# A change to a kernel

A Trainium2 kernel in raw Bass. Each change is traced through the code before it is run; then its result is given, and at the end why.

## The inputs

The reference program's inputs, by name, type and shape:

~~~text
L0_attn_a_x: float32 [8, 512, 256]
L0_attn_a_Wq: float32 [512, 256]
L0_attn_a_Wkv_down: float32 [64, 256]
L0_attn_a_Wk_up: float32 [512, 64]
L0_attn_a_Wv_up: float32 [512, 64]
L0_attn_a_Wo: float32 [256, 512]
L0_attn_b_w_qkv: float32 [256, 768]
L0_attn_b_b_qkv: float32 [768]
L0_attn_b_w_out: float32 [256, 256]
L0_attn_b_b_out: float32 [256]
L0_ffn_wqkv: float32 [2, 256, 1536]
L0_ffn_q_scale: float32 [2, 64]
L0_ffn_k_scale: float32 [2, 64]
L0_ffn_wo: float32 [2, 512, 256]
L0_ffn_ln_g: float32 [2, 256]
L0_ffn_ln_b: float32 [2, 256]
L0_ffn_w1: float32 [2, 256, 1364]
L0_ffn_b1: float32 [2, 1364]
L0_ffn_w2: float32 [2, 682, 256]
L0_ffn_b2: float32 [2, 256]
~~~

## The kernel

This version passes the check below. Parts that the changes do not touch are left out, as marked.

~~~python
from contextlib import ExitStack
import numpy as np
import concourse.bass as bass
from concourse import mybir
F32 = mybir.dt.float32
ALU = mybir.AluOpType
ACT = mybir.ActivationFunctionType
AX = mybir.AxisListType.X
P = 128
SEQS, TOKENS, DIM = 8, 512, 256
TILES = TOKENS // P
FC = DIM // P
HEADS, HD = 8, 64
INNER = HEADS * HD
PAIRS = HEADS // 2
RANK = 64
BHEADS, BHD, BROW = 16, 16, 32
GROUPS = BHEADS * BROW // P
HID = int(DIM * 4 * 2 / 3)
HC = -(-HID // P)
HLAST = HID - (HC - 1) * P
GATE_AT = 64
WLAST = GATE_AT + HLAST
UP = 2 * (HC - 1) * P + 2 * WLAST
DEPTH = 2
WINDOW = 128
EPS_LN, EPS_B = 1e-5, 1e-6
DEN_MIN, DEN_MAX = 1e-12, 2.0 ** 62
MASKED = -1e30
LOW = 3e38
EXP_TABLES = "natural_log_exp_and_others"
PLAN = [("a", 0), ("f", 0), ("f", 1), ("b", 0), ("f", 0), ("f", 1)]
UNITS = len(PLAN) * SEQS
A_PAIRS = 1
B_TILES = [(1, 0), (2,), (3,)]
BSTEPS = BHEADS // 2 * len(B_TILES)
def b_blocks(i):
    out, at = [], 0
    for t in B_TILES[i % 3]:
        out.append((t, at, P * (t + 1)))
        at += P * (t + 1)
    return out
def b_width(i):
    return sum(n for _, _, n in b_blocks(i))
B_TURNS = [([(0, 0), (1, 0)], [(0, 1), (0, 2), (1, 1), (1, 2)]),
           ([(0, 0), (0, 1), (1, 0), (1, 1)], [(0, 2), (1, 2)]),
           ([(0, 0), (0, 1), (1, 0), (1, 1)], [(0, 3), (1, 3), (0, 2), (1, 2)])]
B_OWN = [4, 2, 2]
UP_G = [(0, 1), (2, 3), (4,)]
DOWN_TILES = [0, 2, 1, 3]
UP_H = [(HC - 1, 0), (1, 2), (3, 4)]
LAST_ROWS = [slice(0, HLAST), slice(GATE_AT, WLAST)]
def up_at(kind, m):
    if m == HC - 1:
        return 2 * (HC - 1) * P, WLAST
    return m * P + ((HC - 1) * P if kind == "up_g" else 0), P
def turned_to(i, k, block):
    for half in range(2):
        if (k, block) in B_TURNS[i % 3][half]:
            return 512 * half + P * B_TURNS[i % 3][half].index((k, block))
def tile_part(k, t):
    return k // 2 * 4 + 2 * t + k % 2
def stage_of(u):
    return PLAN[u // SEQS][0]
def depth_of(u):
    return PLAN[u // SEQS][1]
STEPS = {"a": 2 * HEADS, "f": HEADS, "b": BSTEPS}
PER_OUT = {"a": 4, "f": 2, "b": 6}
ATT = [(u, k) for u in range(UNITS) for k in range(STEPS[stage_of(u)])]
FIRST_B = [stage for stage, _ in PLAN].index("b") * SEQS
def early(u, k):
    return u == FIRST_B and k < 3
def early_group(u, k):
    return u == FIRST_B and k < 6
RINGS = {"a": (6, 4), "f": (4, 2), "b": (4, 2)}
def ring_slots():
    slots, before, last = {}, {}, {}
    for n, (u, k) in enumerate(ATT):
        n_prob, n_pt = RINGS[stage_of(u)]
        if early(u, k):
            n_prob = 2
        names = {"prob": f"prob{n % n_prob}", "st": f"st{n % 4}", "pt": f"pt{n % n_pt}"}
        slots[u, k] = names
        before[u, k] = {kind: last.get(name) for kind, name in names.items()}
        for name in names.values():
            last[name] = (u, k)
    return slots, before
SLOTS, BEFORE = ring_slots()
ENGINE = {}
# ... lines 90 to 97 left out
B_COST = {"bclip": (0.08, 0.262), "bnum": (0.1, 0.21), "bguess": (0.15, 0.475), "bclose": (0.1, 0.277), "bmul": (0.45, 0.525),
          "exp": (0.64, 0.24), "mix": (0.05, 0.305)}
def cost(kind, u, i):
# ... lines 101 to 114 left out
        "pt_a": {"a": 0.59, "f": 0.57}, "pt_b": {"a": 0.65, "f": 0.5}}
    if kind in by_stage:
        return by_stage[kind][st]
    if kind in ("up_g", "gate") and i == 2:
        return {"up_g": 1.78, "gate": 0.7}[kind]
    if kind == "down":
        return 2.9 if i % 2 else 2.3
    flat = {"xt": 0.95, "qk": 3.7, "vv": 3.7, "spread": 0.93, "aq": 3.6, "lat": 2.9, "fold_q": 2.5, "fold_o": 2.5, "fold_q_c": 1.03, "fold_o_c": 1.23, "bqkv": 3.3,
            "bk": 0.65, "bq": 0.62, "proj": 1.72, "xt2": 1.0, "up_g": 3.55, "up_h": 3.55, "down": 2.85, "sel": 2.5, "fan": 0.62,
            "xt_c": 1.12, "raw": 1.9, "v_c": 1.0, "q_c": 0.57, "aq_c": 0.95, "av_c": 0.4, "bsq": 0.82,
            "bk_c": 0.5, "bq_c": 0.5, "out": 0.53, "olog": 1.12, "out_b": 0.62, "osum": 1.2,
            "gelu": 5.6, "bn_h": 1.9, "nrm_h": 1.4, "cos": 1.25, "ss": 1.65, "join": 2.8, "k_c": 0.6, "ak_c": 0.65,
            "row": 0.85, "bss": 0.6, "res": 1.2,
# ... lines 128 to 131 left out
LANDING = {"load_in": 9.0, "load_sel": 3.0, "load_out": 6.0, "load_rot": 6.0, "load_up": 12.0, "kept": 5.0, "moved": 3.2, "dup_a": 2.6, "dup_b": 2.6, "back_in": 4.0}
def paired(u, k):
    return (u, k if stage_of(u) == "b" else k | 1)
def normed_before(u):
    return max([v for v in range(u) if stage_of(v) != "f" or depth_of(v) == 0], default=-1)
def parts_of(u):
    st, n, b = stage_of(u), u // SEQS, u % SEQS
    steps, out = STEPS[st], []
    final = (lambda k, i=0: (k, u, i))
    def put(kind, i, due, *follows):
        out.append((kind, i, due, [f for f in follows if f is not None]))
    def made():
        if n == 0:
            return None
        if PLAN[n - 1][0] != "f":
            return ("res", u - SEQS, 0)
        return ("back" if PLAN[n - 1][1] == DEPTH - 1 else "res2", u - SEQS, 0)
    def used(v):
        return ("mix", v, STEPS[stage_of(v)] - 1) if v >= 0 else None
    h = u - 1.0
    if b == 0:
        old = u - 1
        put("load_in", 0, h, *([] if n == 0 else [("qk", old, 3), ("vv", old, 1)] if PLAN[n - 1][0] == "f" else
# ... lines 155 to 226 left out
        at = u + k / steps
        turned = [("turn_a", *old["prob"]), ("turn_b", *old["prob"])] if old["prob"] else []
# ... lines 229 to 289 left out
        per = PER_OUT[st]
# ... lines 291 to 310 left out
    after = lambda late: u + .9 if u == FIRST_B - 1 else u + 1 + late
# ... lines 312 to 323 left out
    put("gelu", 0, after(.5), final("gate", HC // 2 - 1), final("up_h", 0))
    for i in range(HC // 2):
        put("up_h", i, after(.6 + .1 * i), final("xt2_c"), final("gate", HC // 2 - 1))
        put("hid", i, after(.6 + .1 * i), final("up_h", i), final("gelu"))
    for i in range(TILES):
        put("down", i, after(.9), final("hid", HC // 2 - 1), ("load_up", n * SEQS, 0))
    put("res2", 0, after(.95), final("down", 3), final("bias"))
    if depth_of(u) == DEPTH - 1:
        put("back_in", 0, after(.3), final("xt2"), ("back", u - 1, 0), ("kept", u - SEQS, 0))
        put("back", 0, after(.95), final("res2"), final("back_in"))
        if u >= UNITS - SEQS:
            put("store", 0, u + 2, final("back"))
    return out
READERS = {"xt": ["xt_c"], "qk": ["raw"], "vv": ["v_c"], "spread": ["q_c", "k_c"], "aq": ["aq_c"], "lat": ["ak_c", "av_c"],
           "fold_q": ["fold_q_c"], "fold_o": ["fold_o_c"], "bqkv": ["row"], "bk": ["bk_c"], "bq": ["bq_c"], "bden": ["bclip"],
           "bdot": ["bnum"], "score": ["low", "exp"], "turn_a": ["pt_a"], "turn_b": ["pt_b"], "sel": ["olog", "osum"], "fan": ["out_b"], "xt2": ["xt2_c"],
           "up_g": ["gate"], "up_h": ["hid"], "proj": ["res"], "down": ["res2"]}
def holder_of(part):
    kind, u, i = part
    if kind == "turn_b" and stage_of(u) == "b":
        return ("turn_a", u, i)
    return (kind, u, 0) if kind in ("proj", "down") else part
NARROW = ("bk", "bq", "turn_a", "turn_b", "sel", "fan")
BANKS = 7
def rooms(part):
    kind, u, i = part
    st = stage_of(u)
    pairs, single = [(f"wide{k}", (2 * k, 2 * k + 1)) for k in range(3)], (f"bank{BANKS - 1}", (BANKS - 1,))
    if st == "a" and kind in ("score", "turn_a", "turn_b"):
        return [single] + [(f"bank{k}", (k,)) for k in range(A_PAIRS * 2, BANKS - 1)]
    if kind in NARROW and not (kind == "turn_a" and st == "b"):
        return [single]
    return pairs[:A_PAIRS] if st == "a" else pairs
def readers_of(part):
    kind, u, i = part
    last = [(r, u, 0 if kind in ("proj", "down") else i) for r in READERS[kind]]
    if kind == "turn_a" and stage_of(u) == "b":
        last.append(("pt_b", u, i))
    if kind == "score" and stage_of(u) == "f":
        last.remove(("exp", u, i))
    return last
HOP = 0.2
PATIENCE = 0.3
# ... lines 367 to 375 left out
    end, place, before = {}, {}, {}
# ... lines 377 to 451 left out
ORDER, PLACE, HELD, QUEUES = ordered()
NTH = {part: k + 1 for kind in QUEUES for k, part in enumerate(QUEUES[kind])}
def nth(kind, u, i=0):
    return NTH.get((kind, u, i), 0)
def local_span(t):
    return slice(256 * t + (P if t == 0 else 0), 256 * (t + 1))
class Gate:
    def __init__(self, eng):
        self.eng, self.seen = eng, {}
    def wait_ge(self, sem, value):
        if value > self.seen.get(id(sem), 0):
            self.seen[id(sem)] = value
            self.eng.wait_ge(sem, value)
class Signals:
    pass
SEMS = ("const zero bn_h var_h rstd_h nrm_h xt xt_c qk raw sq sin cos ss clip rn add join spread q_c k_c vv v_c "
        "load_fold fold_q fold_q_c fold_o fold_o_c aq aq_c lat ak_c av_c bqkv row bsq bv bss brow bk bk_c bq bq_c bias_b "
        "score bden bdot low inv exp wt wt_b bclip bnum bln bguess bclose binv bmul turn_a turn_b neg pt_a pt_b mix sel fan out olog oexp osum out_b load_sel "
        "proj res moved bn_f bn_f2 var_f rstd_f nrm_f bias xt2 xt2_c up_g gate gelu up_h hid down res2 back_in back store "
        "load_in load_out load_small load_up load_down load_rot dup_a dup_b rot pad_v pad_out pad_down").split()
def build(nc, d):
    stack = ExitStack()
    with stack:
        def sb(name, *shape):
            return stack.enter_context(nc.sbuf_tensor(name, [P, *shape], F32))
        S = {name: stack.enter_context(nc.semaphore("s_" + name)) for name in SEMS}
        S_X = [stack.enter_context(nc.semaphore(f"s_x{b}")) for b in range(SEQS)]
        S_SAVED = [stack.enter_context(nc.semaphore(f"s_saved{b}")) for b in range(SEQS)]
        resid = sb("resid", SEQS, TILES, DIM)
        w_in = sb("w_in", 3072)
# ... lines 482 to 484 left out
        w_down = sb("w_down", HC, DIM)
# ... lines 486 to 490 left out
        ident = sb("ident", P)
        local_mask = sb("local_mask", 2 * P)
        causal_floor = sb("causal_floor", 5 * P)
        causal_keep = sb("causal_keep", P)
# ... lines 495 to 504 left out
        hid = sb("hid", HC, TOKENS)
        raw = [sb(f"raw{s}", 2 * INNER) for s in range(2)]
        sines = [sb(f"sines{s}", 2 * INNER) for s in range(2)]
        turned = [sb(f"turned{s}", 2 * INNER) for s in range(2)]
# ... lines 509 to 512 left out
        stat_f = sb("stat_f", 112)
        st = {f"st{i}": sb(f"st{i}", 16) for i in range(4)}
        over4 = lambda a: a.rearrange("p (g n) -> p g n", g=GROUPS)
        prob = {f"prob{i}": sb(f"prob{i}", 2 * TOKENS) for i in range(4)}
        prob_t = {f"pt{i}": sb(f"pt{i}", 2 * TOKENS) for i in range(2)}
        by_head = lambda a, n: a.rearrange("p (h n) -> p h n", n=n)
        fold_wq, fold_wo = ([by_head(a[0:HD, :], DIM) for a in two_of] for two_of in (raw, sines))
        fold_wk, fold_wv = (by_head(turned[1][0:HD, at:at + 512], RANK) for at in (0, 512))
        b_hid = hid[:, :, :].rearrange("p m n -> p (m n)")
        prob["prob4"], prob["prob5"] = b_hid[:, 0:1024], b_hid[:, 1024:2048]
        prob_t["pt2"], prob_t["pt3"] = b_hid[:, 2048:3072], x_2[:, 0:1024]
        b_den = [w_up_room[:, 0:768], w_up_room[:, 768:1536], w_up_room[:, 1536:2560]]
        b_inv = [x_2[:, 0:768], x_2[:, 768:1536], b_hid[:, 2048:3072]]
        q_half, k_half = w_up_room[:, 2560:3072], x_2[:, 1536:2048]
# ... lines 527 to 529 left out
        def rows_home(u, g):
            return early_rows if early_group(u, 6 * g) else [q_rows[g % 2], k_rows[g % 2], q_half, k_half]
        def close_home(u, i):
            pair = [prob["prob2"], prob["prob3"]] if early(u, i) else [a[(nth("bguess", u, i) - 1) % 3] for a in (b_den, b_inv)]
            return [a[:, 0:2 * b_width(i)] for a in pair]
        def close_free(gate, u, i):
            if early(u, i):
                gate.wait_ge(S["bmul"], nth("bmul", u, i) - 1)
                gate.wait_ge(S["turn_a"], nth("turn_a", u - 1, STEPS["f"] - 1))
                gate.wait_ge(S["turn_b"], nth("turn_b", u - 1, STEPS["f"] - 1))
            else:
                gate.wait_ge(S["bmul"], nth("bmul", u, i) - 3)
                if u == FIRST_B:
                    gate.wait_ge(S["down"], nth("down", u - 1, TILES - 1))
                    gate.wait_ge(S["up_h"], nth("up_h", u - 1, len(UP_H) - 1))
                    gate.wait_ge(S["back"], nth("back", u - 1))
# ... lines 546 to 550 left out
        wide = {f"wide{i}": stack.enter_context(nc.psum_tensor(f"wide{i}", [P, 1024], F32)) for i in range(3)}
        o_ps = stack.enter_context(nc.psum_tensor("o_ps", [P, 512], F32))
        turn_ps = stack.enter_context(nc.psum_tensor("turn_ps", [P, 512], F32))
# ... lines 554 to 557 left out
        def rows4(a, t, lo, n):
            return a[:, :, t * P:(t + 1) * P].rearrange("p g (h e) -> p g h e", e=BROW)[:, :, :, lo:lo + n]
        def load_count(n, of):
            per = {"load_in": {"a": 1, "f": 1, "b": 2}, "load_out": {"a": 0, "f": 1, "b": 5}}[of]
            return 16 * sum(per[PLAN[k][0]] for k in range(n + 1))
        def f_count(n):
            return sum(PLAN[k][0] == "f" for k in range(n + 1))
        def resid_ready(gate, u):
            n, b = u // SEQS, u % SEQS
            if n == 0:
                gate.wait_ge(S_X[b], 16)
            elif PLAN[n - 1][0] != "f":
                gate.wait_ge(S["res"], nth("res", u - SEQS))
            elif PLAN[n - 1][1] == DEPTH - 1:
                gate.wait_ge(S["back"], nth("back", u - SEQS))
            else:
                gate.wait_ge(S["res2"], nth("res2", u - SEQS))
        low_after, low_total = {}, 0
        for _, u, i in QUEUES["low"]:
            low_total += TILES if stage_of(u) == "f" else 1
            low_after[u, i] = low_total
        def low_count(u, i):
            return low_after[u, i]
        def psum_read(pe, part):
# ... lines 582 to 584 left out
            elif kind == "aq":
                pe.wait_ge(S["aq_c"], nth("aq_c", u, i))
            elif kind == "lat":
                pe.wait_ge(S["ak_c"], nth("ak_c", u))
                pe.wait_ge(S["av_c"], nth("av_c", u))
            elif kind == "fold_q":
                pe.wait_ge(S["fold_q_c"], 1)
            elif kind == "fold_o":
                pe.wait_ge(S["fold_o_c"], 1)
            elif kind == "bqkv":
                pe.wait_ge(S["row"], nth("row", u, i))
            elif kind == "qk":
                pe.wait_ge(S["sq"], nth("raw", u, i))
# ... lines 598 to 635 left out
        def prob_free(gate, u, i):
            if BEFORE[u, i]["prob"]:
                gate.wait_ge(S["turn_a"], nth("turn_a", *BEFORE[u, i]["prob"]))
                gate.wait_ge(S["turn_b"], nth("turn_b", *BEFORE[u, i]["prob"]))
        def st_free(gate, u, i):
            if BEFORE[u, i]["st"]:
                v, j = BEFORE[u, i]["st"]
                if stage_of(v) == "b":
                    gate.wait_ge(S["exp"], nth("exp", v, j))
                else:
                    gate.wait_ge(S["wt"], nth("wt", v, j))
                if stage_of(v) == "a":
                    gate.wait_ge(S["wt_b"], nth("inv", v, j))
        def pt_free(gate, u, i):
            if BEFORE[u, i]["pt"]:
                gate.wait_ge(S["mix"], nth("mix", *paired(*BEFORE[u, i]["pt"])))
        def att_done(gate, u):
            if u >= 0:
                gate.wait_ge(S["mix"], nth("mix", u, STEPS[stage_of(u)] - 1))
        def x_t_read(gate, u):
            if u < 0:
                return
            if stage_of(u) == "a":
                gate.wait_ge(S["aq"], nth("aq", u, 1))
                gate.wait_ge(S["lat"], nth("lat", u))
            elif stage_of(u) == "b":
                gate.wait_ge(S["bqkv"], nth("bqkv", u, TILES - 1))
            else:
                gate.wait_ge(S["qk"], nth("qk", u, TILES - 1))
                gate.wait_ge(S["vv"], nth("vv", u, 1))
        def rows_free(gate, u, g):
            if g >= 2:
                gate.wait_ge(S["bdot"], nth("bdot", u, 6 * (g - 1) - 1))
            elif u > 3 * SEQS:
                gate.wait_ge(S["bdot"], nth("bdot", u - 1, 6 * (g + 3) - 1))
            elif g == 0:
                gate.wait_ge(S["join"], nth("join", u - 1, TILES - 1))
            else:
                gate.wait_ge(S["down"], nth("down", u - 1, TILES - 1))
        def heads(a):
            return a.rearrange("p (h e) -> p h e", e=HD)
        def halves(a):
            return a.rearrange("p (h u e) -> p h u e", u=2, e=HD // 2)
        def b_rows(i):
            return [slice(k * b_width(i) + at, k * b_width(i) + at + n) for k in range(2) for t, at, n in b_blocks(i)]
        def blocks(a):
            return a.rearrange("p (c n) -> p c n", n=P)
        def two(a, n):
            return a.rearrange("p (k n) -> p k n", k=2)[:, :, n]
        block = stack.enter_context(nc.Block())
        @block.tensor
        def tensor_program(eng):
            pe = Gate(eng)
            def mm(out, lhsT, rhs, start, stop):
                return eng.matmul(out, lhsT, rhs, start=start, stop=stop, skip_group_check=True)
            def tr(out, in_):
                return eng.transpose(out, in_, ident[:, :])
            pe.wait_ge(S["const"], 16 * 4)
            for part in ORDER["PE"]:
                kind, u, i = part
                s, n, b = u % 2, u // SEQS, u % SEQS
                ps = buffers.get(PLACE.get(part))
                for held in HELD.get(part, ()):
                    psum_read(pe, held)
# ... lines 700 to 735 left out
                elif kind == "aq":
                    pe.wait_ge(S["xt_c"], nth("xt_c", u))
                    pe.wait_ge(S["fold_q_c"], 1)
                    for k in range(2):
                        for c in range(FC):
                            at = c * INNER + (2 * i + k) * P
                            last = mm(ps[:, k * 512:(k + 1) * 512], w_in[:, at:at + P], x_t[:, c, 1:1 + TOKENS],
                                      c == 0, c == FC - 1)
                    last.then_inc(S["aq"], 1)
                elif kind == "lat":
                    pe.wait_ge(S["xt_c"], nth("xt_c", u))
# ... lines 747 to 750 left out
                    for t in range(TILES):
                        for c in range(FC):
                            at = 1024 + c * 2 * RANK
                            last = mm(ps[:, 512 + t * RANK:512 + (t + 1) * RANK], x_t[:, c, 1 + t * P:1 + (t + 1) * P],
                                      w_in[:, at:at + RANK], c == 0, c == FC - 1)
                    last.then_inc(S["lat"], 1)
                elif kind == "fold_q":
                    pe.wait_ge(S["load_fold"], 16 * 6)
                    for h in range(HEADS):
                        for c in range(FC):
                            at = c * INNER + h * HD
                            last = mm(ps[:, at:at + RANK], fold_wq[h // 4][:, h % 4, c * P:(c + 1) * P], fold_wk[:, h, :],
                                      True, True)
                    last.then_inc(S["fold_q"], 1)
                elif kind == "fold_o":
                    pe.wait_ge(S["load_fold"], 16 * 6)
                    for h in range(HEADS):
                        r, at = 64 * (h % 2), h // 2 * DIM
                        last = mm(ps[r:r + 64, at:at + DIM], fold_wv[:, h, :], fold_wo[h // 4][:, h % 4, :], True, True)
                    last.then_inc(S["fold_o"], 1)
                elif kind == "bqkv":
                    pe.wait_ge(S["xt_c"], nth("xt_c", u))
                    pe.wait_ge(S["load_in"], load_count(n, "load_in"))
                    for c in range(FC):
                        for lo, w in ((0, 512), (512, 256)):
                            at = c * 3 * DIM + lo
                            last = mm(ps[:, lo:lo + w], x_t[:, c, 1 + i * P:1 + (i + 1) * P], w_in[:, at:at + w],
                                      c == 0, c == FC - 1)
                    last.then_inc(S["bqkv"], 1)
                elif kind in ("bk", "bq"):
                    pe.wait_ge(S["brow"], nth("brow", u, TILES - 1))
                    src = (k_t if kind == "bk" else q_t)[s]
                    for t in range(TILES):
# ... lines 784 to 932 left out
                    last.then_inc(S[kind], 1)
                elif kind == "down":
                    pe.wait_ge(S["hid"], nth("hid", u, HC // 2 - 1))
                    pe.wait_ge(S["load_down"], 48 * f_count(n))
                    t = DOWN_TILES[i]
                    for m in range(HC - 1):
                        last = mm(ps[:, t * DIM:(t + 1) * DIM], hid[:, m, t * P:(t + 1) * P], w_down[:, m, :], m == 0, False)
                    if i % 2:
                        for t in DOWN_TILES[i - 1:i + 1]:
                            last = mm(ps[:, t * DIM:(t + 1) * DIM], hid[LAST_ROWS[t // 2], HC - 1, t * P:(t + 1) * P],
                                      w_down[LAST_ROWS[t // 2], HC - 1, :], False, True)
                    last.then_inc(S["down"], 1)
        @block.scalar
        def scalar_program(eng):
            act = Gate(eng)
            table = [None]
            def exp_tables():
                if table[0] != "exp":
                    table[0] = "exp"
                    eng.preload_act_table_set(EXP_TABLES)
            for part in ORDER["ACT"]:
# ... lines 954 to 956 left out
                if kind == "xt_c":
# ... lines 958 to 961 left out
                    eng.activation(x_t[:, 0, 1:1 + TOKENS], ps[:, 0:TOKENS], ACT.Copy)
                    eng.activation(x_t[:, 1, 1:1 + TOKENS], ps[:, TOKENS:2 * TOKENS], ACT.Copy).then_inc(S["xt_c"], 1)
                elif kind == "raw":
                    ps = wide[PLACE["qk", u, i]]
# ... lines 966 to 971 left out
                    act.wait_ge(S["bss"], nth("bss", u - 1, TILES - 1))
                    eng.activation(turned[(o - 1) % 2][:, :], ps[:, :], ACT.Square).then_inc(S["sq"], 1)
                elif kind == "v_c":
                    act.wait_ge(S["vv"], o)
                    att_done(act, u - 2)
                    eng.activation(v[s][:, 2 * i:2 * i + 2, :].rearrange("p t n -> p (t n)"),
                                   wide[PLACE["vv", u, i]][:, :], ACT.Copy).then_inc(S["v_c"], 1)
                elif kind == "q_c":
                    act.wait_ge(S["spread"], o)
# ... lines 981 to 984 left out
                elif kind == "aq_c":
                    act.wait_ge(S["aq"], o)
                    att_done(act, u - 2)
                    eng.activation(q_t[s][:, 2 * i:2 * i + 2, :].rearrange("p c n -> p (c n)"),
                                   wide[PLACE["aq", u, i]][:, :], ACT.Copy, scale=HD ** -0.5).then_inc(S["aq_c"], 1)
                elif kind == "av_c":
                    act.wait_ge(S["lat"], o)
                    att_done(act, u - 2)
                    eng.activation(v[s][:, 0, 0:TILES * RANK], wide[PLACE["lat", u, 0]][:, 512:512 + TILES * RANK], ACT.Copy
                                   ).then_inc(S["av_c"], 1)
                elif kind == "fold_q_c":
                    act.wait_ge(S["fold_q"], 1)
                    eng.activation(w_in[:, 0:FC * INNER], wide[PLACE["fold_q", u, 0]][:, :], ACT.Copy
                                   ).then_inc(S["fold_q_c"], 1)
                elif kind == "bsq":
                    act.wait_ge(S["row"], o)
                    act.wait_ge(S["bss"], o - 1)
                    act.wait_ge(S["spread"], nth("spread", u - 1, TILES - 1))
                    row = raw[(o - 1) % 2]
                    eng.activation(turned[1][:, 0:2 * DIM], row[:, 0:2 * DIM], ACT.Square).then_inc(S["bsq"], 1)
                    act.wait_ge(S["pad_v"], min(u - 3 * SEQS, 1) + 1)
                    att_done(act, u - 2)
                    eng.activation(v[s][:, i, :].rearrange("p (h e) -> p h e", e=BROW)[:, :, 0:BHD],
                                   row[:, 2 * DIM:3 * DIM].rearrange("p (h e) -> p h e", e=BHD), ACT.Copy
                                   ).then_inc(S["bv"], 1)
                elif kind == "bk_c":
                    act.wait_ge(S["bk"], o)
                    rows_free(act, u, i)
                    eng.activation(rows_home(u, i)[1], turn_ps[:, :], ACT.Copy).then_inc(S["bk_c"], 1)
                elif kind == "bq_c":
                    act.wait_ge(S["bq"], o)
                    rows_free(act, u, i)
                    eng.activation(rows_home(u, i)[0], turn_ps[:, :], ACT.Copy).then_inc(S["bq_c"], 1)
                elif kind == "bnum":
                    w = b_width(i)
# ... lines 1020 to 1093 left out
        def vector_program(eng):
            dve = Gate(eng)
            def eps_added(stat):
                var = stat[:, 64:64 + 2 * TILES].rearrange("p (t c) -> p t c", c=2)[:, :, 1]
                return eng.tensor_scalar(stat[:, 80:80 + TILES], var, EPS_LN, None, ALU.add)
            def normalised(dst, src, stat, t):
                return eng.tensor_scalar(dst, src, stat[:, 64 + 2 * t:65 + 2 * t], stat[:, 96 + t:97 + t],
                                         ALU.subtract, ALU.mult)
            for part in ORDER["DVE"]:
# ... lines 1103 to 1164 left out
                    eng.tensor_copy(k_t[s][:, 0, :], wide[PLACE["lat", u, 0]][:, 0:TOKENS]).then_inc(S["ak_c"], 1)
                elif kind == "fold_o_c":
                    dve.wait_ge(S["fold_o"], 1)
                    eng.tensor_copy(w_out[:, :], wide[PLACE["fold_o", u, 0]][:, :]).then_inc(S["fold_o_c"], 1)
                elif kind == "row":
                    row = raw[(o - 1) % 2]
                    dve.wait_ge(S["bqkv"], o)
                    dve.wait_ge(S["load_in"], load_count(n, "load_in"))
                    dve.wait_ge(S["brow"], o - 2)
                    dve.wait_ge(S["bv"], o - 2)
                    dve.wait_ge(S["sin"], nth("sin", u - 1, TILES - 1))
                    dve.wait_ge(S["cos"], nth("cos", u - 1, TILES - 1))
                    eng.tensor_tensor(row[:, 0:3 * DIM], wide[PLACE["bqkv", u, i]][:, 0:3 * DIM], qkv_bias, ALU.add
                                      ).then_inc(S["row"], 1)
                elif kind == "bss":
                    dve.wait_ge(S["bsq"], o)
                    dve.wait_ge(S["brow"], o - 2)
                    dve.wait_ge(S["rn"], nth("rn", u - 1, TILES - 1))
                    eng.tensor_reduce(ss[(o - 1) % 2][:, 0:2, :].rearrange("p z h -> p (z h)"),
                                      turned[1][:, 0:2 * DIM].rearrange("p (h e) -> p h e", e=BHD),
                                      AX, ALU.add).then_inc(S["bss"], 1)
                elif kind == "bclip":
                    w = b_width(i)
                    den, ps = close_home(u, i)[0], wide[PLACE["bden", u, i]]
                    dve.wait_ge(S["const"], 16 * 4)
                    dve.wait_ge(S["bden"], o)
                    close_free(dve, u, i)
                    at = P * (2, 1, 0)[i % 3]
                    eng.scalar_tensor_tensor(out=two(den, slice(0, w)), in0=two(ps[:, :], slice(0, w)), scalar=DEN_MAX,
                                             in1=causal_floor[:, at:at + w].unsqueeze(1).to_broadcast([P, 2, w]),
                                             op0=ALU.min, op1=ALU.max).then_inc(S["bclip"], 1)
# ... lines 1196 to 1210 left out
                        last = eng.tensor_tensor_reduce(pr[:, side], pr[:, side], inv[:, side], -1.0, -LOW, ALU.mult,
                                                        ALU.max, sm[:, 8 + c:9 + c])
                    last.then_inc(S["bmul"], 1)
                elif kind == "low" and stage_of(u) == "f":
                    pr, sm = prob[SLOTS[u, i]["prob"]], st[SLOTS[u, i]["st"]]
                    ps = wide[PLACE["score", u, i]]
                    dve.wait_ge(S["const"], 16 * 4)
                    dve.wait_ge(S["score"], nth("score", u, i))
                    prob_free(dve, u, i)
                    st_free(dve, u, i)
                    for t in range(TILES):
                        eng.tensor_tensor_reduce(pr[:, local_span(t)], ps[:, local_span(t)],
                                                 local_mask[:, P if t == 0 else 0:256], -1.0, LOW, ALU.add, ALU.min,
                                                 sm[:, t:t + 1]).then_inc(S["low"], 1)
                elif kind == "low" and stage_of(u) == "a":
# ... lines 1226 to 1228 left out
                    eng.tensor_reduce(st[SLOTS[u, step]["st"]][:, t:t + 1], buffers[PLACE["score", u, i]][:, :], AX, ALU.max,
                                      negate=True).then_inc(S["low"], 1)
                elif kind == "inv":
                    sm = st[SLOTS[u, i]["st"]]
# ... lines 1233 to 1315 left out
                elif kind == "hid":
# ... lines 1317 to 1319 left out
                    for k, m in enumerate(UP_H[i]):
# ... lines 1321 to 1323 left out
                        for rows, cols in parts:
                            last = eng.scalar_tensor_tensor(
                                out=hid[rows, m, cols], in0=ps[rows, 512 * k + cols.start:512 * k + cols.stop],
                                scalar=bias_up[rows, m:m + 1], in1=hid[rows, m, cols], op0=ALU.add, op1=ALU.mult)
                    last.then_inc(S["hid"], 1)
                elif kind == "res2":
                    dst = resid[:, b].rearrange("p t f -> p (t f)")
                    dve.wait_ge(S["down"], nth("down", u, TILES - 1))
                    dve.wait_ge(S["bias"], nth("bias", u))
                    eng.tensor_tensor(dst, wide[PLACE["down", u, 0]][:, :], dst, ALU.add).then_inc(S["res2"], 1)
        @block.gpsimd
        def gpsimd_program(eng):
            pool = Gate(eng)
            eng.memset(minus_half[:, :], -0.5)
            eng.memset(x_t[:, :, 0:1], 0.0).then_inc(S["zero"], 1)
            eng.memset(shifted[:, :, :], 0.0).then_inc(S["zero"], 1)
            pool.wait_ge(S["zero"], 2)
            for part in ORDER["POOL"]:
                kind, u, i = part
                s, n, b = u % 2, u // SEQS, u % SEQS
                o = NTH[part]
                if kind == "rstd_h":
                    pool.wait_ge(S["var_h"], o)
                    eng.tensor_tensor(stat_h[:, 96:96 + TILES], stat_h[:, 80:80 + TILES], minus_half[:, 0:TILES], ALU.pow
                                      ).then_inc(S["rstd_h"], 1)
                elif kind == "bias_b":
                    pool.wait_ge(S["nrm_h"], nth("nrm_h", u))
                    pool.wait_ge(S["load_out"], load_count(n, "load_out"))
                    eng.tensor_tensor(resid[:, b], resid[:, b], bias_row[:, :].unsqueeze(1).to_broadcast([P, TILES, DIM]),
                                      ALU.add).then_inc(S["bias_b"], 1)
                elif kind == "pad_v":
                    att_done(pool, u - 2)
# ... lines 1356 to 1393 left out
                elif kind == "brow":
# ... lines 1395 to 1403 left out
                    eng.tensor_scalar(rows4(k_t[s], i, BHD + 1, 1), one4(small[:, 1, :]), 1.0, 1.0, ALU.mult, ALU.mult
                                      ).then_inc(S["brow"], 1)
                elif kind == "wt":
                    pr, sm = prob[SLOTS[u, i]["prob"]], st[SLOTS[u, i]["st"]]
                    pool.wait_ge(S["inv"], o)
                    if stage_of(u) == "f":
                        for t in range(TILES):
# ... lines 1411 to 1415 left out
                elif kind == "rstd_f":
                    pool.wait_ge(S["var_f"], o)
                    eng.tensor_tensor(stat_f[:, 96:96 + TILES], stat_f[:, 80:80 + TILES], minus_half[:, 0:TILES], ALU.pow
                                      ).then_inc(S["rstd_f"], 1)
                elif kind == "bias":
                    pool.wait_ge(S["nrm_f"], TILES * o)
                    pool.wait_ge(S["load_small"], 16 * 9 * f_count(n))
                    eng.tensor_tensor(resid[:, b], resid[:, b], bias_row[:, :].unsqueeze(1).to_broadcast([P, TILES, DIM]),
                                      ALU.add).then_inc(S["bias"], 1)
                elif kind == "back":
                    dst = resid[:, b].rearrange("p t f -> p (t f)")
                    pool.wait_ge(S["back_in"], 16 * o)
                    pool.wait_ge(S["res2"], nth("res2", u))
                    eng.tensor_tensor(dst, dst, x_n2[:, :, :].rearrange("p t f -> p (t f)"), ALU.add
                                      ).then_inc(S["back"], 1)
        @block.sync
        def sync_program(eng):
            sp = Gate(eng)
            def dma(dst, src):
                return eng.dma_start(dst, src, allow_slow_non_contiguous=True)
            def over(a, c):
                return a.rearrange("p (c n) -> p c n", c=c)
            def rows_of(a):
                return a.rearrange("(c p) n -> p c n", p=P)
            dma(resid[:, 0], d["x"][0].rearrange("(t p) f -> p t f", p=P)).then_inc(S_X[0], 16)
            dma(ident[:, :], d["ident"]).then_inc(S["const"], 16)
            dma(local_mask[:, :], d["local_mask"]).then_inc(S["const"], 16)
            dma(causal_floor[:, :], d["causal_floor"]).then_inc(S["const"], 16)
            dma(causal_keep[:, :], d["causal_keep"]).then_inc(S["const"], 16)
            for part in ORDER["SP"]:
                kind, u, i = part
                n, b = u // SEQS, u % SEQS
                what, depth = PLAN[n]
                if kind == "load_in":
                    if n:
                        x_t_read(sp, u - 1)
                        if PLAN[n - 1][0] == "b":
                            sp.wait_ge(S["row"], nth("row", u - 1, TILES - 1))
                    if what == "a":
                        by_rows = lambda a: a.rearrange("(h e) n -> e h n", e=HD)
                        for k in range(2):
                            dma(fold_wq[k], by_rows(d["a_wq"][k * 256:k * 256 + 256])).then_inc(S["load_fold"], 16)
                        dma(fold_wk, by_rows(d["a_wk"])).then_inc(S["load_fold"], 16)
                        dma(over(w_in[:, 1024:1280], FC), rows_of(d["a_wd_t"])).then_inc(S["load_in"], 16)
                        dma(fold_wv, by_rows(d["a_wv"])).then_inc(S["load_fold"], 16)
                        for k in range(2):
                            dma(fold_wo[k], by_rows(d["a_wo_t"][k * 256:k * 256 + 256])).then_inc(S["load_fold"], 16)
                        for k in range(1, SEQS):
                            dma(resid[:, k], d["x"][k].rearrange("(t p) f -> p t f", p=P)).then_inc(S_X[k], 16)
                    elif what == "b":
                        dma(over(w_in[:, 0:FC * 3 * DIM], FC), rows_of(d["b_wqkv"])).then_inc(S["load_in"], 16)
                        dma(qkv_bias, d["b_bqkv"].unsqueeze(0).to_broadcast([P, 3 * DIM])).then_inc(S["load_in"], 16)
                    else:
                        dma(over(w_in[:, :], FC), rows_of(d["f_wqkv"][depth])).then_inc(S["load_in"], 16)
                elif kind == "load_sel":
                    sp.wait_ge(S["down"], nth("down", u - 1, TILES - 1))
                    dma(sum_rows, d["sum_rows"]).then_inc(S["load_sel"], 16)
                    dma(sum_fan, d["sum_fan"]).then_inc(S["load_sel"], 16)
                elif kind == "load_out":
                    if n:
                        sp.wait_ge(S["proj"], nth("proj", u - 1, TILES - 1))
                    if what == "b":
                        sp.wait_ge(S["pad_out"], nth("pad_out", u))
                        for j in range(4):
                            dma(over(w_out[32 * j:32 * j + BHD, :], GROUPS),
                                d["b_wout"].rearrange("(g j e) n -> j e g n", g=GROUPS, e=BHD)[j]
                                ).then_inc(S["load_out"], 16)
                        sp.wait_ge(S["bias"], nth("bias", u - 1))
                        dma(bias_row[:, :], d["b_bout"].unsqueeze(0).to_broadcast([P, DIM])).then_inc(S["load_out"], 16)
                    else:
                        dma(over(w_out[:, :], PAIRS), rows_of(d["f_wo"][depth])).then_inc(S["load_out"], 16)
                elif kind == "load_rot":
                    if PLAN[n - 1][0] != "a":
# ... lines 1489 to 1529 left out
                elif kind == "back_in":
                    sp.wait_ge(S["xt2"], nth("xt2", u))
                    sp.wait_ge(S["back"], o_before(part))
                    sp.wait_ge(S_SAVED[b], 16 if n < 3 else 32)
                    dma(x_n2[:, :, :].rearrange("p t f -> p (t f)"), d["kept"][b]).then_inc(S["back_in"], 16)
                elif kind in ("dup_a", "dup_b"):
                    half = 0 if kind == "dup_a" else 1
                    here, there = slice(64 * half, 64 * half + 64), slice(64 - 64 * half, 128 - 64 * half)
                    sp.wait_ge(S["bk_c"], nth("bk_c", u, i))
                    sp.wait_ge(S["bq_c"], nth("bq_c", u, i))
                    if i:
                        sp.wait_ge(S["bdot"], nth("bdot", u, 6 * (i - 1) + 3 * half + 2))
                    elif u > 3 * SEQS:
                        sp.wait_ge(S["bdot"], nth("bdot", u - 1, 18 + 3 * half + 2))
                    else:
                        sp.wait_ge(S["join"], nth("join", u - 1, TILES - 1))
                    if u == FIRST_B and i:
                        sp.wait_ge(S["down"], nth("down", u - 1, TILES - 1))
                        sp.wait_ge(S["back"], nth("back", u - 1))
                    q_in, k_in, q_out, k_out = rows_home(u, i)
                    dma(q_out[there, :], q_in[here, :]).then_inc(S[kind], 16)
                    dma(k_out[there, :], k_in[here, :]).then_inc(S[kind], 16)
                elif kind == "store":
                    sp.wait_ge(S["back"], nth("back", u))
                    dma(d["out"][b].rearrange("(t p) f -> p t f", p=P), resid[:, b]).then_inc(S["store"], 16)
            sp.wait_ge(S["store"], 16 * SEQS)
def o_before(part):
    return NTH[part] - 1
def constants():
    half = np.arange(0, HD, 2, dtype=np.float32)
# ... lines 1560 to 1574 left out
    sums, fan = np.zeros((GROUPS, P, BHEADS)), np.zeros((GROUPS, BHEADS, P))
# ... lines 1576 to 1585 left out
def kernel(**inputs):
# ... lines 1587 to 1598 left out
    values, gate = arrays["f_w1"][:, :, :HID], arrays["f_w1"][:, :, HID:]
# ... lines 1600 to 1607 left out
    d = {k[3:]: nc.dram_tensor(k, v.shape, F32, kind="ExternalInput").ap() for k, v in arrays.items()}
    d["out"] = nc.dram_tensor("out", (SEQS, TOKENS, DIM), F32, kind="ExternalOutput").ap()
    d["kept"] = nc.dram_tensor("kept", (SEQS, P, TILES * DIM), F32).ap()
# ... lines 1611 to 1614 left out
~~~

## The check

Each version is built for the chip and then run in the instruction-level simulator with its race detector on. The run must end, and the outputs must be finite and agree with the reference within bounds. A version can fail by a data race, a semaphore race, a deadlock, NaN or inf, wrong values, a read of memory that it has not written, or a refusal by the build. The simulator fills memory that was never written with NaN and refuses most reads of bytes that still belong to an earlier tile.

## Change 1, to the kernel above

~~~diff
--- before.py
+++ after.py
@@ -118,7 +118,7 @@
     if kind in ("up_g", "gate") and i == 2:
         return {"up_g": 1.78, "gate": 0.7}[kind]
     if kind == "down":
-        return 2.9 if i % 2 else 2.3
+        return 3.4 if i == TILES - 1 else 2.3
     flat = {"xt": 0.95, "qk": 3.7, "vv": 3.7, "spread": 0.93, "aq": 3.6, "lat": 2.9, "fold_q": 2.5, "fold_o": 2.5, "fold_q_c": 1.03, "fold_o_c": 1.23, "bqkv": 3.3,
             "bk": 0.65, "bq": 0.62, "proj": 1.72, "xt2": 1.0, "up_g": 3.55, "up_h": 3.55, "down": 2.85, "sel": 2.5, "fan": 0.62,
             "xt_c": 1.12, "raw": 1.9, "v_c": 1.0, "q_c": 0.57, "aq_c": 0.95, "av_c": 0.4, "bsq": 0.82,
@@ -145,7 +145,7 @@
             return None
         if PLAN[n - 1][0] != "f":
             return ("res", u - SEQS, 0)
-        return ("back" if PLAN[n - 1][1] == DEPTH - 1 else "res2", u - SEQS, 0)
+        return ("res2", u - SEQS, 0)
     def used(v):
         return ("mix", v, STEPS[stage_of(v)] - 1) if v >= 0 else None
     h = u - 1.0
@@ -327,12 +327,12 @@
         put("hid", i, after(.6 + .1 * i), final("up_h", i), final("gelu"))
     for i in range(TILES):
         put("down", i, after(.9), final("hid", HC // 2 - 1), ("load_up", n * SEQS, 0))
-    put("res2", 0, after(.95), final("down", 3), final("bias"))
     if depth_of(u) == DEPTH - 1:
         put("back_in", 0, after(.3), final("xt2"), ("back", u - 1, 0), ("kept", u - SEQS, 0))
-        put("back", 0, after(.95), final("res2"), final("back_in"))
-        if u >= UNITS - SEQS:
-            put("store", 0, u + 2, final("back"))
+        put("back", 0, after(.6), final("bias"), final("back_in"))
+    put("res2", 0, after(.95), final("down", 3), final("bias"), final("back"))
+    if u >= UNITS - SEQS:
+        put("store", 0, u + 2, final("res2"))
     return out
 READERS = {"xt": ["xt_c"], "qk": ["raw"], "vv": ["v_c"], "spread": ["q_c", "k_c"], "aq": ["aq_c"], "lat": ["ak_c", "av_c"],
            "fold_q": ["fold_q_c"], "fold_o": ["fold_o_c"], "bqkv": ["row"], "bk": ["bk_c"], "bq": ["bq_c"], "bden": ["bclip"],
@@ -465,7 +465,7 @@
 class Signals:
     pass
 SEMS = ("const zero bn_h var_h rstd_h nrm_h xt xt_c qk raw sq sin cos ss clip rn add join spread q_c k_c vv v_c "
-        "load_fold fold_q fold_q_c fold_o fold_o_c aq aq_c lat ak_c av_c bqkv row bsq bv bss brow bk bk_c bq bq_c bias_b "
+        "ident load_fold_q load_fold_o fold_q fold_q_c fold_o fold_o_c aq aq_c lat ak_c av_c bqkv row bsq bv bss brow bk bk_c bq bq_c bias_b "
         "score bden bdot low inv exp wt wt_b bclip bnum bln bguess bclose binv bmul turn_a turn_b neg pt_a pt_b mix sel fan out olog oexp osum out_b load_sel "
         "proj res moved bn_f bn_f2 var_f rstd_f nrm_f bias xt2 xt2_c up_g gate gelu up_h hid down res2 back_in back store "
         "load_in load_out load_small load_up load_down load_rot dup_a dup_b rot pad_v pad_out pad_down").split()
@@ -516,8 +516,8 @@
         prob = {f"prob{i}": sb(f"prob{i}", 2 * TOKENS) for i in range(4)}
         prob_t = {f"pt{i}": sb(f"pt{i}", 2 * TOKENS) for i in range(2)}
         by_head = lambda a, n: a.rearrange("p (h n) -> p h n", n=n)
-        fold_wq, fold_wo = ([by_head(a[0:HD, :], DIM) for a in two_of] for two_of in (raw, sines))
-        fold_wk, fold_wv = (by_head(turned[1][0:HD, at:at + 512], RANK) for at in (0, 512))
+        fold_wq, fold_wo = by_head(raw[0][:, :], DIM), by_head(sines[0][:, :], DIM)
+        fold_wk, fold_wv = (by_head(turned[1][:, at:at + 256], RANK) for at in (0, 256))
         b_hid = hid[:, :, :].rearrange("p m n -> p (m n)")
         prob["prob4"], prob["prob5"] = b_hid[:, 0:1024], b_hid[:, 1024:2048]
         prob_t["pt2"], prob_t["pt3"] = b_hid[:, 2048:3072], x_2[:, 0:1024]
@@ -568,8 +568,6 @@
                 gate.wait_ge(S_X[b], 16)
             elif PLAN[n - 1][0] != "f":
                 gate.wait_ge(S["res"], nth("res", u - SEQS))
-            elif PLAN[n - 1][1] == DEPTH - 1:
-                gate.wait_ge(S["back"], nth("back", u - SEQS))
             else:
                 gate.wait_ge(S["res2"], nth("res2", u - SEQS))
         low_after, low_total = {}, 0
@@ -690,7 +688,7 @@
                 return eng.matmul(out, lhsT, rhs, start=start, stop=stop, skip_group_check=True)
             def tr(out, in_):
                 return eng.transpose(out, in_, ident[:, :])
-            pe.wait_ge(S["const"], 16 * 4)
+            pe.wait_ge(S["ident"], 16)
             for part in ORDER["PE"]:
                 kind, u, i = part
                 s, n, b = u % 2, u // SEQS, u % SEQS
@@ -755,18 +753,21 @@
                                       w_in[:, at:at + RANK], c == 0, c == FC - 1)
                     last.then_inc(S["lat"], 1)
                 elif kind == "fold_q":
-                    pe.wait_ge(S["load_fold"], 16 * 6)
-                    for h in range(HEADS):
+                    pe.wait_ge(S["load_fold_q"], 16 * 2)
+                    for g in range(PAIRS):
                         for c in range(FC):
-                            at = c * INNER + h * HD
-                            last = mm(ps[:, at:at + RANK], fold_wq[h // 4][:, h % 4, c * P:(c + 1) * P], fold_wk[:, h, :],
-                                      True, True)
+                            for j in (0, 1):
+                                r, half = slice(64 * j, 64 * j + 64), (c + j) % 2
+                                at = half * INNER + (2 * g + j) * HD
+                                last = mm(ps[:, at:at + RANK], fold_wq[r, g, half * P:(half + 1) * P], fold_wk[r, g, :],
+                                          True, True)
                     last.then_inc(S["fold_q"], 1)
                 elif kind == "fold_o":
-                    pe.wait_ge(S["load_fold"], 16 * 6)
-                    for h in range(HEADS):
-                        r, at = 64 * (h % 2), h // 2 * DIM
-                        last = mm(ps[r:r + 64, at:at + DIM], fold_wv[:, h, :], fold_wo[h // 4][:, h % 4, :], True, True)
+                    pe.wait_ge(S["load_fold_o"], 16 * 2)
+                    for g in range(PAIRS):
+                        for r in (0, 64):
+                            last = mm(ps[r:r + 64, g * DIM:(g + 1) * DIM], fold_wv[r:r + 64, g, :], fold_wo[r:r + 64, g, :],
+                                      True, True)
                     last.then_inc(S["fold_o"], 1)
                 elif kind == "bqkv":
                     pe.wait_ge(S["xt_c"], nth("xt_c", u))
@@ -936,9 +937,9 @@
                     pe.wait_ge(S["load_down"], 48 * f_count(n))
                     t = DOWN_TILES[i]
                     for m in range(HC - 1):
-                        last = mm(ps[:, t * DIM:(t + 1) * DIM], hid[:, m, t * P:(t + 1) * P], w_down[:, m, :], m == 0, False)
-                    if i % 2:
-                        for t in DOWN_TILES[i - 1:i + 1]:
+                        last = mm(ps[:, t * DIM:(t + 1) * DIM], hid[:, m, t * P:(t + 1) * P], w_down[:, m, :], m == 0 and t % 2 == 0, False)
+                    if i == TILES - 1:
+                        for t in DOWN_TILES:
                             last = mm(ps[:, t * DIM:(t + 1) * DIM], hid[LAST_ROWS[t // 2], HC - 1, t * P:(t + 1) * P],
                                       w_down[LAST_ROWS[t // 2], HC - 1, :], False, True)
                     last.then_inc(S["down"], 1)
@@ -1186,7 +1187,7 @@
                 elif kind == "bclip":
                     w = b_width(i)
                     den, ps = close_home(u, i)[0], wide[PLACE["bden", u, i]]
-                    dve.wait_ge(S["const"], 16 * 4)
+                    dve.wait_ge(S["const"], 16 * 3)
                     dve.wait_ge(S["bden"], o)
                     close_free(dve, u, i)
                     at = P * (2, 1, 0)[i % 3]
@@ -1214,7 +1215,7 @@
                 elif kind == "low" and stage_of(u) == "f":
                     pr, sm = prob[SLOTS[u, i]["prob"]], st[SLOTS[u, i]["st"]]
                     ps = wide[PLACE["score", u, i]]
-                    dve.wait_ge(S["const"], 16 * 4)
+                    dve.wait_ge(S["const"], 16 * 3)
                     dve.wait_ge(S["score"], nth("score", u, i))
                     prob_free(dve, u, i)
                     st_free(dve, u, i)
@@ -1330,6 +1331,7 @@
                     dst = resid[:, b].rearrange("p t f -> p (t f)")
                     dve.wait_ge(S["down"], nth("down", u, TILES - 1))
                     dve.wait_ge(S["bias"], nth("bias", u))
+                    dve.wait_ge(S["back"], nth("back", u))
                     eng.tensor_tensor(dst, wide[PLACE["down", u, 0]][:, :], dst, ALU.add).then_inc(S["res2"], 1)
         @block.gpsimd
         def gpsimd_program(eng):
@@ -1425,7 +1427,7 @@
                 elif kind == "back":
                     dst = resid[:, b].rearrange("p t f -> p (t f)")
                     pool.wait_ge(S["back_in"], 16 * o)
-                    pool.wait_ge(S["res2"], nth("res2", u))
+                    pool.wait_ge(S["bias"], nth("bias", u))
                     eng.tensor_tensor(dst, dst, x_n2[:, :, :].rearrange("p t f -> p (t f)"), ALU.add
                                       ).then_inc(S["back"], 1)
         @block.sync
@@ -1438,10 +1440,7 @@
             def rows_of(a):
                 return a.rearrange("(c p) n -> p c n", p=P)
             dma(resid[:, 0], d["x"][0].rearrange("(t p) f -> p t f", p=P)).then_inc(S_X[0], 16)
-            dma(ident[:, :], d["ident"]).then_inc(S["const"], 16)
-            dma(local_mask[:, :], d["local_mask"]).then_inc(S["const"], 16)
-            dma(causal_floor[:, :], d["causal_floor"]).then_inc(S["const"], 16)
-            dma(causal_keep[:, :], d["causal_keep"]).then_inc(S["const"], 16)
+            dma(ident[:, :], d["ident"]).then_inc(S["ident"], 16)
             for part in ORDER["SP"]:
                 kind, u, i = part
                 n, b = u // SEQS, u % SEQS
@@ -1452,16 +1451,16 @@
                         if PLAN[n - 1][0] == "b":
                             sp.wait_ge(S["row"], nth("row", u - 1, TILES - 1))
                     if what == "a":
-                        by_rows = lambda a: a.rearrange("(h e) n -> e h n", e=HD)
-                        for k in range(2):
-                            dma(fold_wq[k], by_rows(d["a_wq"][k * 256:k * 256 + 256])).then_inc(S["load_fold"], 16)
-                        dma(fold_wk, by_rows(d["a_wk"])).then_inc(S["load_fold"], 16)
+                        dma(fold_wq, rows_of(d["a_wq"])).then_inc(S["load_fold_q"], 16)
+                        dma(fold_wk, rows_of(d["a_wk"])).then_inc(S["load_fold_q"], 16)
                         dma(over(w_in[:, 1024:1280], FC), rows_of(d["a_wd_t"])).then_inc(S["load_in"], 16)
-                        dma(fold_wv, by_rows(d["a_wv"])).then_inc(S["load_fold"], 16)
-                        for k in range(2):
-                            dma(fold_wo[k], by_rows(d["a_wo_t"][k * 256:k * 256 + 256])).then_inc(S["load_fold"], 16)
+                        dma(fold_wv, rows_of(d["a_wv"])).then_inc(S["load_fold_o"], 16)
+                        dma(fold_wo, rows_of(d["a_wo_t"])).then_inc(S["load_fold_o"], 16)
                         for k in range(1, SEQS):
                             dma(resid[:, k], d["x"][k].rearrange("(t p) f -> p t f", p=P)).then_inc(S_X[k], 16)
+                        dma(local_mask[:, :], d["local_mask"]).then_inc(S["const"], 16)
+                        dma(causal_floor[:, :], d["causal_floor"]).then_inc(S["const"], 16)
+                        dma(causal_keep[:, :], d["causal_keep"]).then_inc(S["const"], 16)
                     elif what == "b":
                         dma(over(w_in[:, 0:FC * 3 * DIM], FC), rows_of(d["b_wqkv"])).then_inc(S["load_in"], 16)
                         dma(qkv_bias, d["b_bqkv"].unsqueeze(0).to_broadcast([P, 3 * DIM])).then_inc(S["load_in"], 16)
@@ -1550,7 +1549,7 @@
                     dma(q_out[there, :], q_in[here, :]).then_inc(S[kind], 16)
                     dma(k_out[there, :], k_in[here, :]).then_inc(S[kind], 16)
                 elif kind == "store":
-                    sp.wait_ge(S["back"], nth("back", u))
+                    sp.wait_ge(S["res2"], nth("res2", u))
                     dma(d["out"][b].rearrange("(t p) f -> p t f", p=P), resid[:, b]).then_inc(S["store"], 16)
             sp.wait_ge(S["store"], 16 * SEQS)
 def o_before(part):
~~~

### Trace

**Step 1. The hunks in order.**
- `cost`: the planned time of `down`, scheduling only.
- `made()`: always names `res2` for a stage that follows an "f".
- `parts_of`: `back` now follows `bias` and `back_in`; `res2` follows `down`, `bias` and `back`; `store` follows `res2`.
- `SEMS`: `load_fold` becomes `load_fold_q` and `load_fold_o`; `ident` is new.
- Fold views: 128 partitions of `raw[0]`, `sines[0]`, `turned[1]`.
- `resid_ready`: the `back` branch goes.
- PE: first wait on `ident`; new loops in `fold_q` and `fold_o`; new start flags and closing loop in `down`.
- DVE: `const` 48 in `bclip` and the "f" `low`; `res2` waits on `back`.
- Pool: `back` waits on `bias` instead of `res2`.
- SP: three `const` DMAs move into the "a" `load_in`; fold loads become four DMAs; `store` waits on `res2`.

**Step 2. Fold views and loads.** `raw[0]` is [128, 1024], so `by_head(raw[0][:, :], DIM)` is [128, 4, 256], and `sines[0]` likewise. `turned[1]` gives columns 0:256 and 256:512, each [128, 4, 64], disjoint. `rows_of` is `"(c p) n -> p c n"` with p=128, so row 128c+p lands at partition p, group c. Row 128g + 64j + e is head 2g+j, element e. Partitions 64j:64j+64 of group g therefore hold head 2g+j, all written by the DMA. Each semaphore gets two increments of 16, and PE waits for `16 * 2`, the full total. No partial count is waited on.

**Step 3. `fold_q` values.** For g=0: c=0, j=0 has half 0, at=0; c=0, j=1 has half 1, at=512+64=576; c=1, j=0 has half 1, at=512; c=1, j=1 has half 0, at=64. The old rule was `c * INNER + h * HD`: head 0 at 0 and 512, head 1 at 64 and 576. They match. At g=3, j=1: columns 448 and 960, as before for head 7. Both operands use the same partitions `r`, K=64, M=128, N=64. Each product is a single `True, True` matmul, so clearing the bank's written-bits loses no sum.

**Step 4. Do the row tiles of `fold_q` collide in a bank?** The PSUM page of the Trainium skill says two TensorE writes from different row tiles into one bank and quadrant at the same time collide. The sequence is (rows 0, bank 0), (rows 64, bank 1), (rows 0, bank 1), (rows 64, bank 0), then (rows 0, bank 0) again. The freely concurrent pair, first and second, uses different banks. The third needs rows 0 and so follows the first, but its start can meet the tail of the second, which is rows 64 in the same bank. Nothing but PE queue order separates those two. A narrow exposure remains, with disjoint columns and no accumulation; the values cannot be disturbed by ordering. This stays open as a possible bank conflict.

**Step 5. `fold_o`.** For g=0, r=0 writes partitions 0:64 and r=64 writes 64:128 of columns 0:256. The row tiles share a bank but not a quadrant. The skill's measured collision is per bank × quadrant, which these avoid. The old placement `r = 64 * (h % 2)`, `h // 2 * DIM` is the same. Clearing by `first_mm` covers only the written quadrants and nothing accumulates. Closed.

**Step 6. `down` accumulation.** The 1024-column tensor spans banks of 512 columns: tiles 0 and 1 in the first, 2 and 3 in the second. `DOWN_TILES = [0, 2, 1, 3]`.
- i=0, t=0: m=0 starts, clearing the first bank's bits; columns 0:256 get set.
- i=1, t=2: starts, clearing the second bank.
- i=2, t=1: start is False; columns 256:512 still have clear bits, so m=0 overwrites and m=1..4 add.
- i=3, t=3: the same in the second bank.

M is 128, so all four quadrants were cleared. Then the remainder is added to tiles 0, 2, 1, 3. No start occurs after tiles 0 and 2 open, so no partial sum is lost. The old start on tile 1 would have cleared tile 0's bits, but that start is gone.

HLAST is 682−640=42: tiles 0 and 1 use rows 0:42, tiles 2 and 3 use rows 64:106. The sequence is (rows 0, first bank), (rows 64, second bank), twice: each row tile keeps its own bank. `holder_of` maps all four parts to `("down", u, 0)`, so the banks stay held. `res2` waits for `nth("down", u, TILES - 1)`, on the part that now does the closing.

**Step 7. `back` before `res2`: is `resid` ordered?** Pool `bias` waits for all `nrm_f` reads, then adds into `resid[:, b]`. `back` waits on `S["bias"]` and on `back_in`, then adds `x_n2`. DVE `res2` waits on `down`, `bias` and `back`, then adds PSUM. All three writers form a chain, and the sum has the same terms. For depth 0, `nth("back", u)` is 0 and `Gate.wait_ge` emits nothing.

**Step 8. Who took `back` as "resid final"?** `resid_ready` now waits on `res2`, the last writer. `store` does too. `close_free` and the `dup` branch wait on `back` to free the `x_2` room; `back` still follows the read of `x_n2`, and `hid` is guarded there by `down`. `back_in` waits on the previous `back`, still after that read. The rewrite of `kept` lies behind `res`, which is behind `res2`, which waits on `back`, which waits on `back_in`. Closed for the printed users; the hidden part of `sync_program` is not decided here.

**Step 9. Can the new waits form a cycle?** `back` needs `bias` and the DMA; `back_in` needs `xt2`, the earlier `back` and the saved copy. None needs `res2` of the same unit. The real waits equal the listed follows. A depth-0 `res2` names a `back` part that does not exist; the old list already named `("back", u - 1, 0)` at u=16, where unit 15 is depth 0, and `final` names were resolved by the same `ordered`. No cycle appears.

**Step 10. `const` and `ident`.** PE reads `ident` behind its own full 16. `const` totals 48 from three DMAs in the "a" `load_in`, issued once. The printed readers wait for `16 * 3`, so no printed wait asks for 64. `causal_keep`'s reader is in omitted lines. The semaphore names grow by two, from 106 to 108, plus 16 per-sequence ones, below the 256 on the core, of which some are reserved.

**Step 11. Early reuse of the fold rooms.** The writers of `raw[0]` and `turned[1]` come behind `qk` of unit 8 or later or, in stage "b", behind `bqkv`, and PE issues both after `fold_q` and `fold_o`; the skill says matmuls complete in program order. The omitted writers of `sines[0]` are not decided here.

**Step 12. Weighing.** Every value and every printed wait closes. The riskiest accesses are the tiles 1 and 3 matmuls without start, closed by `m == 0 and t % 2 == 0` under the bank-wide clear. The remaining doubt is the row-tile neighbour in `fold_q`, a possible bank conflict, then an unseen wait on an old total. The forecast is a pass.

Verdict before the run: it passes the check (chance of passing: 76 in 100).

### Result

The version failed with a data race.

~~~text
PsumBankConflict: PSUM bank conflict (core 0): PE WRITE(wide0) and the earlier PE WRITE(wide0) both use PSUM bank 1, partitions 0-31, and nothing orders them: the earlier instruction is PE instruction #10 and engine PE is only synchronized with PE instructions through #8. PSUM collision: two Tensor Engine matmuls from different row tiles (stationary operands at SBUF partitions 64 and 0, tiling mode 64x128) write the same PSUM bank quadrant (partitions 0-127 and 0-127) without ordering. The PE array runs different row tiles of one tiling mode concurrently; on trn2 this is NRT error 1004 (PSUM_COLLISION) at 4 or more fp32 columns per matmul and silently wrong sums at 1-2 columns.
Prior Instruction I-65 :  PE Matmult out=[dt.float32@wide0_set+576:[[1024, 128], [1, 64]]] in=[dt.float32@turned1_set+65536:[[1024, 64], [1, 64]], dt.float32@raw0_set+65664:[[1024, 64], [1, 128]]] start_tensor_calc=True stop_tensor_calc=True tile_size=(64, 128) tile_position=(64, 0) 
Current Instruction I-66 :  PE Matmult out=[dt.float32@wide0_set+512:[[1024, 128], [1, 64]]] in=[dt.float32@turned1_set:[[1024, 64], [1, 64]], dt.float32@raw0_set+128:[[1024, 64], [1, 128]]] start_tensor_calc=True stop_tensor_calc=True tile_size=(64, 128) tile_position=(0, 0) 
~~~

## Trying a fix

Step 4 found this fault: I-65, rows 64 at offset 576, and I-66, rows 0 at 512, both write bank 1 unordered. A repair must give each row tile one bank; `fold_q_c` can restore the head order, which keeps the paired tiles without PE waits.

~~~diff
--- before.py
+++ after.py
@@ -759,5 +759,5 @@
                             for j in (0, 1):
                                 r, half = slice(64 * j, 64 * j + 64), (c + j) % 2
-                                at = half * INNER + (2 * g + j) * HD
+                                at = j * INNER + (half * PAIRS + g) * RANK
                                 last = mm(ps[:, at:at + RANK], fold_wq[r, g, half * P:(half + 1) * P], fold_wk[r, g, :],
                                           True, True)
@@ -996,5 +996,6 @@
                 elif kind == "fold_q_c":
                     act.wait_ge(S["fold_q"], 1)
-                    eng.activation(w_in[:, 0:FC * INNER], wide[PLACE["fold_q", u, 0]][:, :], ACT.Copy
+                    eng.activation(w_in[:, 0:FC * INNER].rearrange("p (m j e) -> p j m e", j=2, e=RANK),
+                                   wide[PLACE["fold_q", u, 0]][:, :].rearrange("p (j m e) -> p j m e", j=2, e=RANK), ACT.Copy
                                    ).then_inc(S["fold_q_c"], 1)
                 elif kind == "bsq":
~~~

Rows 0 now write only columns 0:512 and rows 64 only 512:1024. With m = 4 * half + g, the copy moves 512j + 64m to 128m + 64j, which is the old 512 * half + 64 * (2g + j). Both views have three free dimensions. New risk is the permuted view in the copy; an unseen wait for the old `const` total could also surface. `fold_o` and `down` keep row tiles apart by quadrant or bank, so a pass is likely. Chance of passing: 85 in 100.

The patched version passed the check.

The run confirms the repair in the simulator; the patched version was not run on a chip. The patch cures the fault without a wait. Given up are the bank alternation within each row tile and the straight copy in `fold_q_c`. "A repair must give each row tile one bank" is too strong: waits between the conflicting matmuls would also order them. The printed `fold_o` and `down` need no such mending.

## Why change 1 failed

The PSUM page of the Trainium skill gives the rule, as the message does: different row tiles of one tiling mode may not write one bank × quadrant unordered, and queue order is not enough. Before the change every `fold_q` operand lay in partitions `0:HD`, so all its matmuls shared one row tile.

A chip would be harmed too: the page measures error 1004 at four or more columns, and these write 64.

The trace in hindsight. Step 4 found the exact pair and rule, then let it go: "A narrow exposure remains" and "Nothing but PE queue order separates those two". Sharing rows 0 with the first matmul orders the third after the first, but not after the second, which runs in the other row tile. "The values cannot be disturbed by ordering" is no defence, since the collision is itself an error. The printed `half = (c + j) % 2` settled it: the bank alternates for each row tile. Step 4 also named the fourth matmul (rows 64, bank 0) and the fifth (rows 0, bank 0) without noting that this pair breaks the same rule.

Step 12 then ranked this known violation as a remaining doubt below a pass. Step 5's reason is sound: its two row tiles write different quadrants. Step 6 is right that in the closing loop each row tile keeps its own bank.

To carry over. When a change splits matmuls into row tiles, list bank, quadrants and row tile for each matmul in issue order: on trn2, different row tiles of one tiling mode writing one bank × quadrant with only PE queue order between them is a fault, even at disjoint columns.
